# A change to a kernel

A Trainium2 kernel in Tile. Each change is traced through the code before it is run; then its result is given, and at the end why.

## The kernel

This version passes the check below. Parts that the changes do not touch are left out, as marked.

~~~python
from contextlib import ExitStack
import concourse.bass as bass
import concourse.tile as tile
from concourse import mybir
from concourse._compat import with_exitstack
F32 = mybir.dt.float32
F32R = mybir.dt.float32r
BF = mybir.dt.bfloat16
F8 = mybir.dt.float8e4
I32 = mybir.dt.int32
AF = mybir.ActivationFunctionType
ALU = mybir.AluOpType
# ... lines 13 to 19 left out
RCLAMP = 82.0
# ... lines 21 to 34 left out
):
    nc = tc.nc
    N, F = x.shape
    NT = (N + P - 1) // P
# ... lines 39 to 42 left out
    HALF = NT // 2
# ... lines 44 to 47 left out
    WA, WB = NA * P, IW - NA * P
# ... lines 49 to 77 left out
    nc.gpsimd.memset(valid, 1.0)
    nc.gpsimd.affine_select(out=valid, in_=valid, compare_op=ALU.is_gt, fill=0.0, base=LAST,
                            pattern=[[0, 1]], channel_multiplier=-1)
    power = const.tile([P, 8], F32, name="power")
    nc.gpsimd.memset(power, -0.5)
    c1 = const.tile([P, 2, 16], F32, name="c1")
    c1a = const.tile([P, 2, 4], F32, name="c1a")
    iv = ident.rearrange("p (x c) -> p x c", c=8)
    nc.vector.tensor_reduce(c1[:, 0, :], iv[:, :, 0:3], AX.X, ALU.add)
    nc.vector.tensor_reduce(c1[:, 1, :], iv[:, :, 3:6], AX.X, ALU.add)
    nc.vector.tensor_scalar(c1[:, 0, :], c1[:, 0, :], 2.0, None, op0=ALU.mult)
    nc.vector.tensor_scalar(c1[:, 1, :], c1[:, 1, :], -2.0, None, op0=ALU.mult)
    nc.vector.tensor_reduce(c1a, c1.rearrange("p o (k s) -> p o s k", s=4), AX.X, ALU.add)
    wa = {li: const.tile([P, FC, 2 * H], F32, name=f"wa{li}") for li, H in ((2, 8), (3, 4))}
    xsum = const.tile([P, FC, NT], F32, name="xsum")
    rec = const.tile([P, NT, 8], F32, name="rec")
    ctd = dram.tile([NT + 1, NP], BF, name="ctd")
    hd = dram.tile([NP, F], F32, name="hd")
    xid = dram.tile([NP, F], F32, name="xid")
    x2 = dram.tile([NP, F], F32, name="x2")
    x3 = dram.tile([NP, F], F32, name="x3")
    md = dram.tile([NP, NP], F8, name="md")
    mask_at = []
    def load_tile(dst, src, t, eng):
        if src.shape[0] == N and t == NT - 1 and LAST < P:
            nc.gpsimd.memset(dst, 0.0)
            for a, z in _row_pieces(LAST):
                eng.dma_start(out=dst[a:z, :], in_=src[t * P + a:t * P + z, :])
        else:
            eng.dma_start(out=dst, in_=src[t * P:(t + 1) * P, :])
    def store_tile(dst, src, t, eng):
        if dst.shape[0] == N and t == NT - 1 and LAST < P:
            for a, z in _row_pieces(LAST):
                eng.dma_start(out=dst[t * P + a:t * P + z, :], in_=src[a:z, :])
        else:
            eng.dma_start(out=dst[t * P:(t + 1) * P, :], in_=src)
    def load_w(pool, src, name, eng=None):
        t = pool.tile([P, FC, src.shape[1]], F32, name=name)
        (eng or nc.scalar).dma_start(out=t, in_=src.rearrange("(c p) m -> p c m", p=P))
        return t
    def load_wide(t, src, eng):
        for e in range(2):
            eng.dma_start(out=t[:, :, e, :FW], in_=src[:, e * FW:(e + 1) * FW].rearrange("(c p) m -> p c m", p=P))
    def rsqrt(out, var):
# ... lines 122 to 135 stand in the diff
        nc.vector.scalar_tensor_tensor(rs[:, :n, 1], mv[:, :n, 0], -1.0, rs[:, :n, 0],
                                       op0=ALU.mult, op1=ALU.mult)
        for s, y in enumerate(ys):
            nc.scalar.activation(y, y, AF.Identity, bias=rs[:, s, 1:2], scale=rs[:, s, 0:1])
    def finish_steps(pool, xin, layer, t0, n, hbufs=6, eng=nc.sync, xbufs=None, xpool=None, ebufs=None, pinned=False,
                     together=False):
        H, D = layer.H, layer.D
        ys, xs, steps = [], [], []
        def load():
            for t in range(t0, t0 + n):
                xr = xpool.tile([P, F], F32, name="xr", tag="hb") if xpool else \
                    pool.tile([P, F], F32, name="xr", bufs=xbufs)
                h = pool.tile([P, F], F32, name="h", bufs=hbufs)
                load_tile(h, hd, t, eng)
                ys.append(h)
                load_tile(xr, xin, t, nc.sync if layer.li == 2 else nc.gpsimd)
                xs.append(xr)
        def divide(s):
            h = ys[s]
# ... lines 155 to 161 stand in the diff
                ins = nc.scalar.activation(e, h, AF.Exp)
                if pinned and layer.li == 2 and (t0, s) == (2, 0):
                    tc.keep_in_program_order(ins)
                xs.append(e)
        def add(s):
            h, xr = ys[s], xs[s]
            if layer.elu:
                nc.vector.scalar_tensor_tensor(xr, xs[n + s], 1.0, xr, op0=ALU.min, op1=ALU.add)
                nc.vector.scalar_tensor_tensor(h, h, 0.0, xr, op0=ALU.max, op1=ALU.add)
            else:
                nc.vector.tensor_tensor(h, h, xr, op=ALU.add)
        steps.append(load)
        if pinned or together:
            steps += [lambda s=s: divide(s) for s in range(n)] + [lambda s=s: add(s) for s in range(n)]
# ... lines 176 to 182 stand in the diff
        for f in steps:
            f()
        return ys
    class Layer:
        def __init__(self, li, H, elu):
            self.li, self.H, self.D, self.elu = li, H, F // H, elu
            self.HS = H // NS
            self.first_rows = None
            self.vd = dram.tile([NP, F], F32, name=f"v{li}")
            self.rd = dram.tile([H, NP], F32, name=f"r{li}")
        def columns(self, pool):
            H, li = self.H, self.li
            self.dc = pool.tile([P, NT, H], F32, name=f"dc{li}")
        def more_columns(self, pool):
            H, li = self.H, self.li
            self.rc = pool.tile([P, NT, H], F32, name="rc")
            self.qc = pool.tile([P, NT, H], F32, name="qc")
            self.sc = pool.tile([P, NT, H], F32, name="sc")
            self.bi = pool.tile([P, NT, H], F32, name="bi")
        def piece_columns(self, pool):
            HS = self.HS
            self.sden = pool.tile([P, NT, 88 * HS], BF, name="sden")
            nc.gpsimd.memset(self.sden, 0.0)
            self.sm = pool.tile([P, NT, 32 * HS], BF, name="sm")
            nc.gpsimd.memset(self.sm, 0.0)
        def project1(self, pool, ps, xt, t, blocks=False):
            xT = pool.tile([P, FC, P], F32, name="xT")
            if blocks:
                tc.keep_in_program_order(nc.vector.transpose(xT, xt))
            else:
                pt = ps.tile([P, FC, P], F32, name="pt")
                for c in range(FC):
                    nc.tensor.transpose(pt[:, c, :], xt[:, c * P:(c + 1) * P], ident)
                nc.scalar.copy(xT, pt)
            nc.vector.tensor_reduce(xsum[:, :, t], xT, AX.X, ALU.add)
            return xT
        def project2(self, pool, bank, wsb, xT, t):
            H, D = self.H, self.D
            pw = [bank(e) for e in range(2)]
            for c in range(FC):
                for e in range(2):
                    nc.tensor.matmul(pw[e][:, :FW + H], xT[:, c, :], wsb[:, c, e, :], start=c == 0, stop=c == FC - 1)
            nc.scalar.activation(self.dc[:, t, :], pw[1][:, FW:FW + H], AF.Exp, scale=ALPHA)
            vt = pool.tile([P, H, D], F32, name="vt")
            for e in range(2):
                nc.scalar.copy((self.rc, self.qc)[e][:, t, :], pw[e][:, FW:FW + H])
                hs = slice(e * H // 2, (e + 1) * H // 2)
                if self.li == 3 and e:
# ... lines 231 to 238 left out
            for a, z in _row_pieces(n):
                (nc.gpsimd if self.li == 0 else nc.sync).dma_start(out=self.vd[t * P + a:t * P + z, :], in_=vv[a:z, :])
# ... lines 241 to 251 left out
        def prepare(self, *args, **kwargs):
            for f in self.prepare_steps(*args, **kwargs):
                f()
        def prepare_steps(self, pool, half, tag="rr", bufs=2, pinned=False, early=False):
            H = self.H
            ts = slice(half * HALF, (half + 1) * HALF)
            rc, qc, sc, bi = (a[:, ts, :] for a in (self.rc, self.qc, self.sc, self.bi))
            def clamp():
                ins = nc.vector.tensor_scalar(rc, rc, RCLAMP, -RCLAMP, op0=ALU.min, op1=ALU.max)
                if pinned:
                    tc.keep_in_program_order(ins)
                nc.scalar.activation(rc, rc, AF.Exp, scale=ALPHA - 1.0)
            def quad(s0, n):
                t0 = half * HALF + s0
                pr = qp.tile([P, 4 * P], F32, name="pr", tag="q")
                for s in range(n):
                    nc.tensor.transpose(pr[:H, s * P:(s + 1) * P], self.rc[:, t0 + s, :], ident)
                rr = pool.tile([H, 4 * P], F32, name="rr", tag=tag, bufs=bufs)
                nc.scalar.copy(rr[:, :n * P], pr[:H, :n * P])
                (nc.gpsimd if early else nc.sync).dma_start(out=self.rd[:, t0 * P:(t0 + n) * P], in_=rr[:, :n * P])
            def scales():
                nc.scalar.activation(qc, qc, AF.Exp, scale=1.0 - ALPHA)
                ins = nc.vector.tensor_scalar(sc.bitcast(I32), qc.bitcast(I32), 0x7F800000, None,
                                              op0=ALU.bitwise_and)
                if early:
                    tc.keep_in_program_order(ins)
                nc.vector.reciprocal(sc, sc)
                nc.vector.tensor_scalar(sc, sc, STEP, None, op0=ALU.mult)
                nc.vector.scalar_tensor_tensor(bi, qc, -1.0, sc, op0=ALU.mult, op1=ALU.mult)
            quads = [lambda s0=s0, n=n: quad(s0, n) for s0, n in QUADS]
            if early:
                return [lambda: [clamp(), scales()]] + quads
            return [clamp] + quads + [scales]
# ... lines 285 to 287 left out
        def cut_steps(self, pool, half, tag="pc", bufs=1, pinned=False, casts=None):
            H, HS = self.H, self.HS
# ... lines 290 to 293 left out
            def chain(c0):
# ... lines 295 to 301 left out
                ins = cast(pc[:, :, :, c0], dc)
                if pinned and not casts:
                    tc.keep_in_program_order(ins)
                ins = nc.vector.tensor_tensor(rest, dc, pc[:, :, :, c0], op=ALU.subtract)
                if pinned and casts:
                    tc.keep_in_program_order(ins)
# ... lines 308 to 326 left out
        def wide_rows(self, ring, u):
            r_ = ring.pop(0)
            ring.append(r_)
# ... lines 330 to 337 left out
        def weights(self, tp, yp, j, h, rb, i0, lo=0, w=IW, pinned=False):
            t = tp.tile([P, IW], F32, name="t")
            ins = nc.vector.scalar_tensor_tensor(t[:, :w], rb[:, lo:lo + w], self.qc[:, j, h:h + 1],
                                                 mask_at[0](j, i0 + lo, w), op0=ALU.max, op1=ALU.mult)
            if pinned:
                tc.keep_in_program_order(ins)
# ... lines 344 to 347 left out
        def unit(self, pools, half, s, background, aside, final=None, ending=None, following=None):
            H, D, HS = self.H, self.D, self.HS
# ... lines 350 to 359 left out
            def den(j0, ys):
# ... lines 361 to 376 left out
                for j, c, k, e in order:
                    a_, w_ = part(c, e)
                    go(c, j0 + j, k, e, self.sden[:, j0 + j, 88 * k + o:88 * k + o + 32],
                       ys[j][k][:, a_:a_ + w_], w_,
                       s == NS - 1 or final is not None and s > 0)
            late = []
            for j in range(NT):
# ... lines 384 to 387 left out
                ts, ys = zip(*([started.pop(j)] if j in started else
# ... lines 389 to 395 left out
                late.append(ys)
                if j % 4 == 0 and j > 0:
                    for j_ in (j - 4, j - 2):
                        den(j_, [late.pop(0), late.pop(0)])
                if background:
                    background.pop(0)()
                if aside:
                    aside.pop(0)()
# ... lines 404 to 457 left out
            if not by_pe:
                end = half == 1 and s == NS - 1
                dd = dram.tile([P, WA // 32, 2 * NS], F32, name=f"dd{self.li}{half}{s}")
# ... lines 461 to 473 left out
                def place(eng=nc.gpsimd):
                    pes = yp.tile([P, HALF, 2, 2, NS], F32, name="pes", tag="y")
                    held.append(pes)
                    for kk in range(4):
                        q0, nq = (0, NA) if kk < 2 else (NA, HALF - NA)
                        src = dd[32 * kk:32 * kk + 32, :4 * nq].rearrange("i (q m) x -> m i q x", m=4)
                        for m in range(4):
                            ins = eng.dma_start(out=pes[32 * m:32 * m + 32, q0:q0 + nq, kk % 2]
                                                .rearrange("p q o s -> p q (o s)"), in_=src[m])
                            if end and kk + m == 0:
                                tc.keep_in_program_order(ins)
                def finish_sums():
                    pes = held[0]
                    if HS == 1:
                        tc.keep_in_program_order(
                            nc.vector.tensor_tensor(pes[:, :, 0], pes[:, :, 0], pes[:, :, 1], op=ALU.add))
                    for k in range(HS):
                        ins = nc.vector.scalar_tensor_tensor(r_[:, :, k, ss], pes[:, :, k, 0, ss], 2.0, r_[:, :, k, ss],
                                                             op0=ALU.mult, op1=ALU.mult)
                        if HS > 1:
                            tc.keep_in_program_order(ins)
# ... lines 495 to 509 left out
            def sums():
                pe = po[0][:, :2 * HALF * H].rearrange("p (q o h) -> p q o h", q=HALF, o=2) if final else \
                    qp.tile([P, HALF, 2, H], F32, name="pe", tag="q")
                held.append(pe)
# ... lines 514 to 517 left out
            def reciprocals():
                pv = held[0].rearrange("p t o (k s) -> p t o k s", k=HS)
                for k in range(HS):
                    ins = nc.vector.tensor_tensor(r_[:, :, k, ss], pv[:, :, 0, k, ss], rc[:, :, k, ss], op=ALU.mult)
                    if HS == 2:
                        tc.keep_in_program_order(ins)
# ... lines 524 to 526 left out
        def last_unit(self, pools, background, aside, slots):
# ... lines 528 to 537 left out
            for e, (lo, w) in enumerate(((0, WA), (WA, WB))):
# ... lines 539 to 541 left out
                def den(j0, ys):
                    for c in range(2):
                        for j, y in enumerate(ys):
                            if j < 2 or len(ys) == 2:
# ... lines 546 to 558 left out
                for j in range(NT):
# ... lines 560 to 563 left out
                    t, y = started.pop(j) if not e and j in started else self.weights(tp, yp, j, s, rb, IW, lo, w)
# ... lines 565 to 567 left out
                    late.append(y)
                    if j % 4 == 0 and j > 0:
                        ys, late = late[:4], late[4:]
                        if j <= SPARE:
                            den(j - 4, ys)
                        else:
                            den(j - 4, ys[:2])
                            den(j - 2, ys[2:])
                    if background:
                        background.pop(0)()
                    if aside:
                        aside.pop(0)()
# ... lines 580 to 587 left out
                if e == 0:
                    while background:
                        background.pop(0)()
                    while aside:
                        aside.pop(0)()
                    background.extend(jobs)
            return jobs
        def last_jobs(self, e, ob, db, pe, slots):
# ... lines 596 to 601 left out
            def transposed(k):
# ... lines 603 to 608 left out
                takes.append(slots(q0, n, pt, e))
            def sums():
                a = pe if e else qp.tile([P, 512], F32, name="pl", tag="q")
                a = a[:, :2 * nq * NS].rearrange("p (q o h) -> p q o h", q=nq, o=2)
                held.append(a)
# ... lines 614 to 630 left out
        def attention(self, rp, extra=None, aside=(), later=None, final=None, slots=None):
            with tc.tile_pool(name="at_t", bufs=3 * self.HS, reuse_waits="tile") as tp, \
                    tc.tile_pool(name="at_y", bufs=7, reuse_waits="tile") as yp, \
                    tc.tile_pool(name="at_v", bufs=3, reuse_waits="tile") as vp, \
                    tc.tile_pool(name="at_s", bufs=2, reuse_waits="tile") as sp, \
                    tc.tile_pool(name="at_po", bufs=1, space=PSUM, reuse_waits="tile") as po_p:
# ... lines 637 to 650 left out
                while jobs:
                    jobs.pop(0)()
# ... lines 653 to 670 left out
    def unit8(self, pools, n, ring, background, aside, ending=None):
# ... lines 672 to 714 left out
        for j in range(NT):
# ... lines 716 to 725 left out
            t, y = made.pop(j)
# ... lines 727 to 731 left out
            late.append((j, y))
            while len(late) > 1 + (n == 0 and j < 2):
                den(*late.pop(0))
            if background:
                background.pop(0)()
            if aside:
                aside.pop(0)()
        if ending:
            ending(sp)
        den(*late.pop(0))
# ... lines 742 to 773 left out
        if not end:
# ... lines 775 to 777 left out
            def sums():
                pe = qp.tile([P, HALF, 2, 2 * NS], F32, name="pe", tag="q")
                held.append(pe)
# ... lines 781 to 785 left out
            def reciprocals():
# ... lines 787 to 792 left out
                if u.wide:
                    tmp = sp.tile([P, HALF, 2, NS - 1], F32, name="tmp", tag="hb")
                    tc.keep_in_program_order(
                        nc.vector.tensor_tensor(tmp, pv[:, 0, :, :, slots], self.sm0[:, :, :, u.parity, slots], op=ALU.add))
                    nc.vector.tensor_copy(self.sm1[:, :, :, u.parity], pv[:, 1, :, :, 0])
                    parts = (tmp, pv[:, 1, :, :, slots])
# ... lines 799 to 802 left out
                for k in range(2):
                    src = parts[k] if u.wide else pv[:, k, :, :, slots]
                    tc.keep_in_program_order(
# ... lines 806 to 809 left out
        for c in range(2):
            ins = nc.vector.transpose(db[:64, c * (WA // 2):(c + 1) * (WA // 2)], pd[c][:64, :WA // 2])
            if c == 0:
                tc.keep_in_program_order(ins)
# ... lines 814 to 818 left out
        dd = dram.tile([P, WA // 32, 2 * NS], F32, name=f"dd{self.li}")
        nc.sync.dma_start(out=dd, in_=red.rearrange("p b o s -> p b (o s)"))
        held = []
        def place(pool):
            pes = pool.tile([P, HALF, 2, 2, NS], F32, name="pes", tag="pes", bufs=1)
            held.append(pes)
            for kk in range(4):
                q0, nq = (0, NA) if kk < 2 else (NA, HALF - NA)
                src = dd[32 * kk:32 * kk + 32, :4 * nq].rearrange("i (q m) x -> m i q x", m=4)
                for m in range(4):
                    ins = nc.sync.dma_start(out=pes[32 * m:32 * m + 32, q0:q0 + nq, kk % 2]
                                            .rearrange("p q o s -> p q (o s)"), in_=src[m])
                    if kk + m == 0:
                        tc.keep_in_program_order(ins)
        for k in range(2):
            nc.vector.tensor_copy(by_head(rec, k), by_head(self.rc, k))
        def finish_sums():
            pes = held[0]
            for k in range(2):
                r_ = by_head(rec, k)
                ab = [pes[:, :, k, o, slots] for o in range(2)]
                for o in range(2):
                    tc.keep_in_program_order(nc.vector.scalar_tensor_tensor(
# ... lines 842 to 847 left out
    def attention8(self, ring, extra, aside, ending):
        with tc.tile_pool(name="at_t", bufs=3, reuse_waits="tile") as tp, \
                tc.tile_pool(name="at_y", bufs=3, reuse_waits="tile") as yp, \
                tc.tile_pool(name="at_v", bufs=3, reuse_waits="tile") as vp, \
                tc.tile_pool(name="at_s", bufs=2, reuse_waits="tile") as sp, \
                tc.tile_pool(name="at_po", bufs=1, space=PSUM, reuse_waits="tile") as po_p:
# ... lines 854 to 859 left out
            while jobs:
                jobs.pop(0)()
# ... lines 862 to 879 left out
    def mask_steps(pool, pieces, lag, on_act, pinned, ahead=0):
        held = []
        def step(k):
            if k < len(pieces):
                held.append(mask_load(pool, *pieces[k], nc.scalar if k < ahead else nc.sync))
            if k >= lag:
                ins = mask_set(held[k - lag], *pieces[k - lag], on_act=(k - lag) in on_act)
                if pinned:
                    tc.keep_in_program_order(ins)
# ... lines 889 to 906 left out
                nc.tensor.matmul(pn[:, :w_], below, ct[:, :w_], start=True, stop=True)
                nc.vector.tensor_scalar(ct[:, :w_], pn[:, :w_], 128.0, None, op0=ALU.min)
                nc.sync.dma_start(out=ctd[:, i0:i0 + w_], in_=ct[:NT + 1, :w_])
                nb = pool.tile([P, 4 * P], F8, name="nb", tag="hb")
                nc.vector.tensor_scalar(nb[:, :w_], ct[:, :w_], 0.0, None, op0=ALU.is_equal, saturate=False)
                nc.sync.dma_start(out=mask0[P - 1:P, NT - 1, i0:i0 + w_], in_=nb[NT:NT + 1, :w_])
            jobs += [lambda f=counts: f(0, NT), none]
        return jobs
    class MaskTiles:
        FIRST = 2
        def __init__(self):
            self.pools = ExitStack()
            self.tiles = {}
        def start(self):
            self.early = self.pools.enter_context(tc.tile_pool(name="mk_a", bufs=1, side="right", reuse_waits="tile"))
            self.tiles = {j: self.early.tile([P, NP], F8, name=f"mk{j}") for j in range(self.FIRST)}
        def rest(self):
            pool = self.pools.enter_context(tc.tile_pool(name="mk_b", bufs=1, reuse_waits="tile"))
            for j in range(self.FIRST, NT):
                self.tiles[j] = pool.tile([P, NP], F8, name=f"mk{j}")
        def load(self, j, half, eng=nc.sync):
            hs = slice(half * IW, (half + 1) * IW)
            ins = eng.dma_start(out=self.tiles[j][:, hs], in_=md[j * P:(j + 1) * P, hs])
            if eng is nc.sync:
                tc.keep_in_program_order(ins)
        def at(self, j, i, w_):
            return self.tiles[j][:, i:i + w_]
    mask_tiles = MaskTiles()
    def sage(first, first_pool, xin, prev, nxt, wsrc, dst, ring):
        G = 2
        GW = G * P
        blocks = [(b * G, b * GW) for b in range(NT // G)]
        order = [(b, t) for b in range(len(blocks)) for t in range(0, NT, 2)]
        RING, AHEAD, FIRST = 16, 8, 8
        with tc.tile_pool(name="sg_z", bufs=1, reuse_waits="tile") as zp, \
                tc.tile_pool(name="sg_k", bufs=1, reuse_waits="tile") as kpa, \
                tc.tile_pool(name="sg_m", bufs=2, reuse_waits="tile") as mbp, \
                tc.tile_pool(name="sg_c", bufs=3, reuse_waits="tile") as cyp:
            groups = [(b, t) for b in range(NT // G) for t in range(0, NT, 4)]
            carry = {}
            def load_carry():
                b, t = groups.pop(0)
                n = min(4, NT - t)
                cy = cyp.tile([P, 4, GW], BF, name="cy")
# ... lines 951 to 958 stand in the diff
            mbs, pks, pools_k = {}, [], [kpa]
            kts = {}
            def load_block(b, t):
                if t == 0:
                    mbs[b] = mbp.tile([P, NT, GW], F8, name="mb")
                nc.sync.dma_start(out=mbs[b][:, t:t + 2, :], in_=md[t * P:(t + 2) * P, b * GW:(b + 1) * GW]
                                  .rearrange("(t p) i -> p t i", p=P))
            def seed(pool, tag):
                pks[:] = [pool.tile([P, 2, GW], F32, name=f"pk{i}", tag=tag or f"pk{i}") for i in range(2)]
                for pk in pks:
                    nc.tensor.matmul(pk, upto, mbs[0][:, 0:2, :], start=True, stop=True)
            def carry_in(k):
                if k < len(order):
                    b, t = order[k]
                    if t % 4 == 0 and groups:
                        load_carry()
                    nc.scalar.copy(pks[k % 2], carry[b, t // 4 * 4][:, t % 4:t % 4 + 2, :])
            def kept():
                k = len(kts) // 2
                if k == len(order):
                    return
                b, t = order[k]
                if b + 1 < len(blocks):
                    for u in range(0, t, 2)[-1:] if t < NT - 2 else (t - 2, t):
                        load_block(b + 1, u)
                pk, mb = pks[k % 2], mbs[b]
                nc.tensor.matmul(pk, upto, mb[:, t:t + 2, :], start=False, stop=True, skip_group_check=True)
                r = k % RING
                kt = pools_k[r >= FIRST].tile([P, 2, GW], F32R, name=f"kt{r}")
# ... lines 988 to 995 stand in the diff
                    tc.tile_pool(name="sa_ps", bufs=2, space=PSUM, reuse_waits="tile") as ps:
                wn = load_w(wp, wnT, "wn", nc.gpsimd)
                wl = load_w(wp, wlT, "wl", nc.gpsimd)
                blb = wp.tile([P, F], F32, name="blb")
                nc.gpsimd.dma_start(out=blb, in_=bl.to_broadcast([P, F]))
                def step1(xt):
                    pt = ps.tile([P, FC, P], F32, name="pt")
                    for c in range(FC):
                        nc.tensor.transpose(pt[:, c, :], xt[:, c * P:(c + 1) * P], ident)
                    xT = sp.tile([P, FC, P], F32, name="xT")
                    nc.scalar.copy(xT, pt)
                    return xT
                def step2(xt, xT, t):
                    pz = ps.tile([P, F], F32, name="pz")
                    for c in range(FC):
                        nc.tensor.matmul(pz, xT[:, c, :], wn[:, c, :], start=c == 0, stop=c == FC - 1)
                    pi = ps.tile([P, F], F32, name="pi")
                    for c in range(FC):
                        nc.tensor.matmul(pi, xT[:, c, :], wl[:, c, :], start=c == 0, stop=c == FC - 1)
                    nc.scalar.copy(zs(t, 0), pz)
                    nc.vector.tensor_tensor(zs(t, 1), pz, zs(t, 0).bitcast(F32), op=ALU.subtract)
                    xi = sp.tile([P, F], F32, name="xi")
                    nc.vector.tensor_tensor(xi, pi, blb, op=ALU.add)
                    nc.vector.scalar_tensor_tensor(xi, xi, 0.01, xi, op0=ALU.mult, op1=ALU.max)
                    nc.vector.tensor_tensor(xi, xi, xt, op=ALU.add)
                    nc.sync.dma_start(out=xid[t * P:(t + 1) * P, :], in_=xi)
                cr = fp.tile([NT, P], BF, name="cr", bufs=1)
                nc.sync.dma_start(out=cr, in_=ctd[NT:NT + 1, :].rearrange("o (t p) -> (o t) p", p=P))
                cnt = zp.tile([P, 3, NT], F32, name="cnt")
                pend = None
                ahead = first
                for t0 in range(0, NT, 2):
                    ys = ahead
                    if t0 in (6, 10):
                        prev.late.pop(0)(fp)
                    if t0 == 8:
                        cf = fp.tile([NT, P], F32, name="cf", bufs=1)
                        nc.scalar.copy(cf, cr)
                        pt = ps.tile([P, FC, P], F32, name="pt")
                        cb = pt[:, 0, :NT]
                        nc.tensor.transpose(cb, cf, ident[:NT, :NT])
# ... lines 1037 to 1043 stand in the diff
                                           t0 < 6)
                        if pend:
                            step2(*pend)
                        pend = (y, xT, t0 + s)
                        if t0 == NT - 2 * FIRST // 2 - 4 and s == 1:
                            seed(qp, "q")
                            carry_in(0)
                            carry_in(1)
                        if t0 + s >= NT - FIRST - 2 and len(kts) < 2 * FIRST:
                            kept()
                            k = len(kts) // 2
                            if k + 1 < FIRST:
                                carry_in(k + 1)
                    if t0 == 0:
                        step2(*pend)
                        pend = None
                step2(*pend)
            first_pool.close()
            mask_tiles.start()
            ring.append((mask_tiles.early, "rba"))
            with tc.tile_pool(name="sb_w", bufs=1, reuse_waits="tile") as wp, \
                    tc.tile_pool(name="sb_k", bufs=1, reuse_waits="tile") as kpb, \
                    tc.tile_pool(name="sb", bufs=1, reuse_waits="tile") as sp, \
                    tc.tile_pool(name="sb_ps", bufs=1, space=PSUM, reuse_waits="tile") as ps, \
                    tc.tile_pool(name="sb_pk", bufs=1, space=PSUM, reuse_waits="tile") as pkp:
                pools_k.append(kpb)
                wsb = wp.tile([P, FC, 2, FW + nxt.H], F32, name="wsb")
                load_wide(wsb, wsrc, nc.sync)
                def bank(e):
                    return qp.tile([P, 512], F32, name="pw1", tag="q") if e else \
                        ps.tile([P, 512], F32, name="pw0")
                bnb = wp.tile([P, F], F32, name="bnb")
                nc.gpsimd.dma_start(out=bnb, in_=bn.to_broadcast([P, F]))
                seed(pkp, None)
                carry_in(FIRST)
                carry_in(FIRST + 1)
                def output(acc, t):
                    xi = sp.tile([P, F], F32, name="xi")
                    nc.gpsimd.dma_start(out=xi, in_=xid[t * P:(t + 1) * P, :])
                    y = sp.tile([P, F], F32, name="y", bufs=2)
                    nc.vector.scalar_tensor_tensor(y, acc, cnt[:, 1, t:t + 1], bnb, op0=ALU.mult, op1=ALU.add)
                    nc.vector.scalar_tensor_tensor(y, y, 0.01, y, op0=ALU.mult, op1=ALU.max)
                    nc.vector.scalar_tensor_tensor(y, y, cnt[:, 2, t:t + 1], xi, op0=ALU.mult, op1=ALU.add)
                    norm_rows(sp, [y], t)
                    store_tile(dst, y, t, nc.sync)
# ... lines 1089 to 1096 left out
                for b in range(len(blocks)):
                    t0, i0 = blocks[b]
                    for s in range(G):
                        acc = ps.tile([P, F], F32, name="acc", bufs=2)
                        for t in range(NT):
# ... lines 1102 to 1107 left out
                            if jobs and (t == 9 and t0 + s > 1 or t == 21):
                                jobs.pop(0)()
                            if side and t == 14:
                                side.pop(0)()
                        if t0 + s == 0:
                            tc.keep_in_program_order(nc.vector.tensor_copy(
                                wsb[:, :, :, FW:], wa[nxt.li].rearrange("p c (e h) -> p c e h", e=2)))
# ... lines 1115 to 1118 left out
                        def job2(t=t0 + s, held=held):
                            nxt.project2(sp, bank, wsb, held["xT"], t)
                            if t == HALF - 1:
                                side.extend(nxt.prepare_steps(sp, 0, "xT", 1))
                                nxt.first_cut = nxt.cut_steps(mask_tiles.early, 0, "pc", 1, False, False)
                                side.extend((nxt.first_cut.pop(0), nxt.first_cut.pop(0)))
# ... lines 1125 to 1127 left out
                            mask_tiles.load(j, 0, nc.gpsimd)
                        nxt.first_rows = nxt.wide_rows(ring, UNITS[0])
                while jobs:
                    jobs.pop(0)()
                nxt.mean(sp, bank, wsb)
    def third(first):
        with tc.tile_pool(name="col3", bufs=1) as cp:
            rp = mask_tiles.early.tile([P, 2, IW], F32, name="rba")
            L3.columns(cp)
            L3.more_columns(cp)
            sums = ExitStack()
            L3.piece_columns(sums.enter_context(tc.tile_pool(name="more3", bufs=1, side="right")))
            with tc.tile_pool(name="p_w", bufs=1, reuse_waits="tile") as wp, \
                    tc.tile_pool(name="p", bufs=3, reuse_waits="tile") as pp, \
                    tc.tile_pool(name="p_f", bufs=2, reuse_waits="tile") as fp, \
                    tc.tile_pool(name="p_ps", bufs=2, space=PSUM, reuse_waits="tile") as ps:
                wsb = wp.tile([P, FC, 2, FW + L3.H], F32, name="wsb")
                def bank(e):
                    return ps.tile([P, 512], F32, name=f"pw{e}")
                pend = None
                ahead = first
                groups = []
                def load_group(t0):
                    if t0 < NT:
                        groups.append(finish_steps(fp, x2, L2, t0, 2, 10, nc.gpsimd if t0 < 4 else nc.sync, 6,
                                                    pinned=t0 == 2))
                        groups[-1][1].pop(0)()
                load_group(2)
                load_wide(wsb, w3, nc.gpsimd)
                nc.vector.tensor_copy(wsb[:, :, :, FW:], wa[3].rearrange("p c (e h) -> p c e h", e=2))
                load_group(4)
                for t0 in range(0, NT, 2):
                    ys = ahead
                    if t0 in (4, 8):
                        L2.late.pop(0)(fp)
                    load_group(t0 + 6)
                    for s, y in enumerate(ys):
                        t = t0 + s
                        store_tile(x3, y, t, nc.sync)
                        xT = L3.project1(pp, ps, y, t)
                        if s == 0 and groups:
                            ahead, steps = groups.pop(0)
                            for f in steps:
                                f()
                        if pend:
# ... lines 1173 to 1179 stand in the diff
                        L3.project2(pp, bank, wsb, *pend)
                        pend = None
                L3.project2(pp, bank, wsb, *pend)
                L3.mean(pp, bank, wsb)
            with tc.tile_pool(name="f3", bufs=2) as fp, tc.tile_pool(name="f4", bufs=1) as gp:
                g = gp.tile([P, HALF, F], F32, name="g")
                st = gp.tile([P, HALF, 2, 6], F32, name="st4")
                mv = gp.tile([P, HALF, 2], F32, name="mv4")
                rs = gp.tile([P, HALF, 2], F32, name="rs4")
                FB = F - P
                none = lambda: None
                def store(y, t, k):
                    store_tile(out, y, t, (nc.sync, nc.gpsimd)[k % 2])
                def later(s):
                    jobs = []
                    if s == 0:
                        jobs += [none] * 12
                        for t0 in range(0, HALF, 2):
                            ys, steps = finish_steps(fp, x3, L3, t0, min(2, HALF - t0), 2, together=True)
                            def stores(ys=ys, t0=t0):
                                for q, y in enumerate(ys):
                                    store_tile(out, y, t0 + q, nc.sync)
                            jobs += steps + [stores]
                    elif s == 1:
                        jobs.append(lambda: nc.gpsimd.dma_start(
                            out=g[:, :, 2 * P:], in_=x3[HALF * P:, 2 * P:].rearrange("(q p) f -> p q f", p=P)))
                    elif s == 2:
                        jobs += [none] * 4
                        for q0 in range(0, HALF, 2):
                            jobs += first_slots(q0, min(2, HALF - q0))
                    else:
                        jobs += [none] * 12
                        jobs += [lambda q=q: nc.vector.bn_stats(out=st[:, q, 0, :], in_=g[:, q, :FB])
                                 for q in range(HALF)]
                    return jobs
                def first_slots(q0, n):
                    y = g[:, q0:q0 + n, :2 * P]
                    xe = []
                    def divide():
                        xr = fp.tile([P, 2, 2 * P], F32, name="xr")
                        nc.gpsimd.dma_start(out=xr[:, :n], in_=x3[(HALF + q0) * P:(HALF + q0 + n) * P, :2 * P]
                                            .rearrange("(q p) f -> p q f", p=P))
                        for q in range(q0, q0 + n):
                            yq = g[:, q, :2 * P].rearrange("p (h d) -> p h d", d=P)
                            nc.vector.tensor_tensor(yq, yq, rec[:, HALF + q, :2].rearrange("p (h e) -> p h e", e=1)
# ... lines 1225 to 1246 left out
                def scale(q0, n, keep, every):
                    def factors():
                        qs = slice(q0, q0 + n)
                        keep(nc.vector.scalar_tensor_tensor(rs[:, qs, 1], mv[:, qs, 0], -1.0, rs[:, qs, 0],
# ... lines 1251 to 1259 left out
                def slots(q0, n, pt, e):
                    keep = tc.keep_in_program_order if e == 1 else lambda ins: ins
                    qs = slice(q0, q0 + n)
                    if e == 2:
                        return [lambda: rsqrt(rs[:, qs, 0], mv[:, qs, 1])] + \
# ... lines 1265 to 1277 left out
                    def stats(q):
                        keep(nc.vector.bn_stats(out=st[:, q, 1, :], in_=g[:, q, FB:]))
                        keep(nc.vector.bn_aggr(out=mv[:, q, :], in_=st[:, q, :, :]))
                    parts = [divide, exp, add1, add2] + [lambda q=q: stats(q) for q in range(q0, q0 + n)]
                    if e == 1:
                        lasts.append((q0, n, parts))
                    return parts
                lasts = []
                L3.attention(rp, lambda pool, half, s: [lambda: L3.prepare(fp, 1, "xr", 2), lambda: L3.cut(fp, 1, "e", 2)]
                             if (half, s) == (0, 0) else [], later=later, final=final, slots=slots)
                keep = tc.keep_in_program_order
                for _, _, parts in lasts:
                    parts[1]()
                for k, (q0, n, parts) in enumerate(lasts):
                    for f in parts[2:]:
                        f()
                    rsqrt(rs[:, q0:q0 + n, 0], mv[:, q0:q0 + n, 1])
# ... lines 1295 to 1300 left out
    L0, L2, L3 = Layer(0, 8, False), Layer(2, 8, True), Layer(3, 4, True)
    for layer, a in ((L0, xsum), (L2, wa[2])):
        layer.sm1 = a.rearrange("p c x -> p (c x)")[:, :4 * HALF].rearrange("p (t o k) -> p t o k", o=2, k=2)
    fin0 = ExitStack()
    f0 = fin0.enter_context(tc.tile_pool(name="fin0", bufs=1, side="right"))
    with tc.tile_pool(name="mask0", bufs=1, reuse_waits="tile") as mp0, \
            tc.tile_pool(name="col0", bufs=1) as cp, \
            tc.tile_pool(name="at_r0", bufs=1, reuse_waits="tile") as rp:
        ring = [(rp, "rba")]
        mask0 = mp0.tile([P, NT, NP], F8, name="mask")
        mask_at.append(lambda j, i, w_: mask0[:, j, i:i + w_])
# ... lines 1312 to 1314 left out
        with tc.tile_pool(name="p_w", bufs=1, reuse_waits="tile") as wp, \
                tc.tile_pool(name="p", bufs=3, reuse_waits="tile") as pp, \
                tc.tile_pool(name="p_r", bufs=8, reuse_waits="tile") as rw0, \
                tc.tile_pool(name="p_ps", bufs=2, space=PSUM, reuse_waits="tile") as ps:
# ... lines 1319 to 1324 left out
            def load(t):
                xt = pp.tile([P, F], F32, name="xt", bufs=5)
                load_tile(xt, x, t, nc.sync if t < 3 else nc.gpsimd)
                return xt
            def attend(pool, tag, dst, wT, a, k, held):
                H = a.shape[1] // 2
# ... lines 1331 to 1345 left out
            xT = L0.project1(pp, ps, load(0), 0)
            held = {}
            wsb = wp.tile([P, FC, 2, FW + L0.H], F32, name="wsb")
            for k in range(FC):
                attend(pp, "wt", wsb[:, :, :, FW:], w0T, a0, k, held)
            load_wide(wsb, w0, nc.scalar)
            pend = (xT, 0)
            for t in range(1, NT):
                xT = L0.project1(pp, ps, load(t), t)
                L0.project2(pp, bank, wsb, *pend)
                pend = (xT, t)
                for _ in range(2 + (t % 3 == 1) if t < NT - 4 else 7):
                    if msteps:
                        msteps.pop(0)()
                if t == HALF + 1:
                    L0.prepare(pp, 0)
                    L0.cut(pp, 0)
                if t == NT - 6:
                    L0.first_rows = L0.wide_rows(ring, UNITS[0])
            L0.project2(pp, bank, wsb, *pend)
            for f in msteps:
                f()
            L0.mean(pp, bank, wsb)
        def first_jobs(pool, n):
            if n == 0:
                parts, cuts = L0.prepare_steps(f0, 1, "h", 2, True, True), L0.cut_steps(f0, 1, "h", 2, True, False)
                return [lambda: None] * 2 + parts[:1] + cuts + count_jobs(pool, 0) + parts[1:]
            if n == 1:
                return count_jobs(pool, 1)
            if n == 2:
                jobs = []
                for li, wT, a in ((2, w2T, a2), (3, w3T, a3)):
                    held = {}
                    jobs += [lambda k=k, li=li, wT=wT, a=a, held=held:
                             attend(f0, "h", wa[li], wT, a, k, held) for k in range(FC)]
                return jobs
            if n == 3:
                return [lambda t=t: tc.keep_in_program_order(
# ... lines 1384 to 1397 left out
    with tc.tile_pool(name="col2", bufs=1) as cp:
# ... lines 1399 to 1402 left out
        with tc.tile_pool(name="fin2", bufs=1, side="right") as f2:
# ... lines 1404 to 1406 left out
            with tc.tile_pool(name="at_r2", bufs=1, reuse_waits="tile") as rp, \
                    tc.tile_pool(name="more2", bufs=1, reuse_waits="tile") as mp:
                ring.insert(0, (rp, "rbb"))
                L2.piece_columns(mp)
                def second_jobs(pool, n):
                    if n == 0:
                        parts, cuts = L2.prepare_steps(mp, 1, "rr", 1, True, True), L2.cut_steps(mask_tiles.early, 1, "pc", 1, True, True)
                        return [L2.first_cut.pop(), lambda: None] + parts[:1] + cuts + [lambda: None] * 4 + parts[1:]
                    return []
                loads = [(j, 0) for j in range(mask_tiles.FIRST, NT)] + [(j, 1) for j in range(NT)]
                def reload(n):
                    for _ in range(4 if n < (NT - mask_tiles.FIRST) // 4 else 2):
                        if loads:
                            mask_tiles.load(*loads.pop(0))
# ... lines 1421 to 1446 left out
def kernel(**inputs):
# ... lines 1448 to 1451 left out
    for name, a in _layout(inputs).items():
        arrays[f"in_{name}_dram"] = a
        args.append(nc.dram_tensor(f"in_{name}_dram", a.shape, mybir.dt.from_np(a.dtype),
                                   kind="ExternalInput").ap())
    n, f = arrays["in_x_dram"].shape
    args.append(nc.dram_tensor("out_0_dram", (n, f), F32, kind="ExternalOutput").ap())
# ... lines 1458 to 1461 left out
~~~

## The check

Each version is built for the chip and then run in the instruction-level simulator with its race detector on. The run must end, and the outputs must be finite and agree with the reference within bounds. A version can fail by a data race, a semaphore race, a deadlock, NaN or inf, wrong values, a read of memory that it has not written, or a refusal by the build. The simulator fills memory that was never written with NaN and refuses most reads of bytes that still belong to an earlier tile. Tile gives a tile its slot at its first write; tiles of one tag take their slots in the order in which the code first writes them, while other ready work may be reordered; a deadlock over slots is found when the kernel is built. The race detector takes semaphore waits and drains, with what follows from them, as order. Queue order serves between TensorE's matmuls and transposes, except in the row-tile case below; on another engine it does not order a compute instruction's write after an earlier compute instruction's read, whatever the distance. It also counts as data races, when nothing orders them, two engines on one PSUM bank and 32-partition quadrant, reads included; two matmuls from different row tiles of one tiling mode into one bank and quadrant; and two Pool instructions in which different Q7 cores both read or both write the same 16 partitions, the cores being counted from each operand's start partition. A wait on an engine's compute instruction covers its earlier compute instructions. Most reads of SBUF or PSUM bytes last written under another tensor's name are refused, padding included.

## Change 1, to the kernel above

~~~diff
--- before.py
+++ after.py
@@ -122,14 +122,16 @@
         n = out.shape[-1]
         return [nc.gpsimd.tensor_scalar(out, var, LN_EPS, None, op0=ALU.add),
                 nc.gpsimd.tensor_tensor(out, out, power[:, :n], op=ALU.pow)]
-    def norm_rows(pool, ys, t0):
+    def norm_rows(pool, ys, t0, pinned=False):
         n = len(ys)
         st = pool.tile([P, 4, 6], F32, name="st")
         mv = pool.tile([P, 4, 2], F32, name="mv")
         rs = pool.tile([P, 4, 2], F32, name="rs")
         for s, y in enumerate(ys):
             nc.vector.bn_stats(out=st[:, s, :], in_=y)
-            nc.vector.bn_aggr(out=mv[:, s, :], in_=st[:, s, :])
+            ins = nc.vector.bn_aggr(out=mv[:, s, :], in_=st[:, s, :])
+            if pinned:
+                tc.keep_in_program_order(ins)
         rsqrt(rs[:, :n, 0], mv[:, :n, 1])
         if t0 + n == NT:
             nc.vector.tensor_tensor(rs[:, n - 1, 0:1], rs[:, n - 1, 0:1], valid, op=ALU.mult)
@@ -155,7 +157,7 @@
             ins = nc.vector.tensor_tensor(h.rearrange("p (h d) -> p h d", h=H), h.rearrange("p (h d) -> p h d", h=H),
                                           rec[:, t0 + s, :H].rearrange("p (h e) -> p h e", e=1).to_broadcast([P, H, D]),
                                           op=ALU.mult)
-            if pinned and t0 > 2:
+            if pinned:
                 tc.keep_in_program_order(ins)
             if layer.elu:
                 e = pool.tile([P, F], F32, name="e", bufs=ebufs)
@@ -176,7 +178,10 @@
         else:
             for s in range(n):
                 steps += [lambda s=s: divide(s), lambda s=s: add(s)]
-        steps.append(lambda: norm_rows(pool, ys, t0))
+                if t0 == 0 and layer.li != 3:
+                    steps.append(lambda s=s: norm_rows(pool, ys[s:s + 1], t0 + s, layer.li == 2))
+        if t0 or layer.li == 3:
+            steps.append(lambda: norm_rows(pool, ys, t0))
         return ys, steps
     def finish(*a):
         ys, steps = finish_steps(*a)
@@ -951,8 +956,6 @@
                 nc.gpsimd.dma_start(out=cy[:, :n, :], in_=ctd[t:t + n, b * GW:(b + 1) * GW]
                                     .rearrange("(o t) i -> o t i", o=1).to_broadcast([P, n, GW]))
                 carry[b, t] = cy
-            load_carry()
-            load_carry()
             zs_ = [zp.tile([P, HALF, 2, F], F32R, name=f"zs{i}") for i in range(2)]
             def zs(t, c):
                 return zs_[t // HALF][:, t % HALF, c, :]
@@ -988,8 +991,6 @@
                 nc.vector.scalar_tensor_tensor(kt, pk, NEIGHBOURS, mb[:, t:t + 2, :],
                                                op0=ALU.is_le, op1=ALU.mult)
                 kts[b, t], kts[b, t + 1] = kt[:, 0, :], kt[:, 1, :]
-            for t in range(0, NT, 2):
-                load_block(0, t)
             with tc.tile_pool(name="sa_w", bufs=1, reuse_waits="tile") as wp, \
                     tc.tile_pool(name="sa", bufs=2, reuse_waits="tile") as fp, \
                     tc.tile_pool(name="sa_t", bufs=2, reuse_waits="tile") as sp, \
@@ -1037,7 +1038,13 @@
                         nc.vector.tensor_scalar(cnt[:, 0, :], cb, NEIGHBOURS, 1.0, op0=ALU.min, op1=ALU.max)
                         nc.vector.reciprocal(cnt[:, 1, :], cnt[:, 0, :])
                         nc.vector.tensor_scalar(cnt[:, 2, :], cb, 0.0, None, op0=ALU.is_gt)
+                    if t0 == 6:
+                        load_carry()
+                        load_carry()
                     for s, y in enumerate(ys):
+                        for t in range(2 * (t0 + s - 6), 2 * (t0 + s - 4), 2):
+                            if 0 <= t < NT and t0 < NT // 2:
+                                load_block(0, t)
                         xT = step1(y)
                         if s == 0 and t0 + 2 < NT:
                             ahead = finish(fp, xin, prev, t0 + 2, 2, 6, nc.sync if t0 else nc.gpsimd, None, None, None,
@@ -1173,7 +1180,11 @@
                             L3.project2(pp, bank, wsb, *pend)
                         pend = (xT, t)
                         if t == HALF + 1:
-                            L3.prepare(pp, 0)
+                            parts = L3.prepare_steps(pp, 0)
+                            parts.pop(0)()
+                        if t == HALF + 2:
+                            for f in parts:
+                                f()
                             L3.first_rows = L3.rows(rp, 0, 0)
                             L3.cut(pp, 0, "pc", 1, False, True)
                     if t0 == 0:
~~~

### Trace

1. The hunks, in order.
   - `norm_rows` gains `pinned`, which pins each `bn_aggr`. Tiles `st`, `mv`, `rs`.
   - `divide` pins for every pinned group, so t0 == 2 is now included.
   - For t0 == 0 and li != 3, the steps normalise one row tile right after its `add`. Other groups keep one `norm_rows`.
   - The two early `load_carry()` calls are gone (tag `cy`, 3 slots).
   - The loop loading all of block 0 of the mask (tag `mb`, 2 slots, `[P, NT, GW]` F8) is gone.
   - In `sage`'s projection loop, two `load_carry()` calls run at t0 == 6, and block 0 is loaded piecewise by a `range` in t0 + s.
   - In `third`, `L3.prepare(pp, 0)` is split: first step at HALF + 1, the rest at HALF + 2.

2. `norm_rows` with one row: `ys[s:s + 1]` gives n = 1, and `st[:, 0, :]` is written by `bn_stats` before `bn_aggr` reads it. `rs[:, :1, 0]` comes from `mv[:, :1, 1]`. The scale loop then reads `rs[:, 0, 1:2]` and `rs[:, 0, 0:1]`, both just written. The test `t0 + n == NT` sees 1 or 2, so the `valid` multiply stays off. Apart from n = 1 the operands stay those of the old call, so legality is unchanged.

3. Does any t0 == 0 group lose its normalisation? The new append sits in the `else` of `if pinned or together`, so a pinned t0 == 0 group with li 0 or 2 would get none. The printed pinned call is `pinned=t0 == 2`, and the printed `together=True` is for L3, which takes the last `if`. The calls that build `first` are in left out lines. Nothing printed triggers the gap.

4. Split prepare in `third`: without `early`, `prepare_steps` returns `[clamp] + quads + [scales]`. At t = HALF + 1, `parts.pop(0)()` runs clamp and its Exp over tiles 0..HALF-1 of `rc`. At t = HALF + 2 the quads and scales run, then `L3.rows` and `L3.cut`. `parts` is a local of the same function and survives the step to the next t. `rd` is still written before `rows` is called. This closes.

5. The pinned `divide` at t0 == 2: inputs are h, `rec` and its output is h in place, all SBUF. The following Exp is already pinned for `(t0, s) == (2, 0)` and follows its divide in code order, so the two pins agree. How other pinned instructions surround them depends partly on left out lines; no cycle shows in the printed ones.

6. `load_carry` at t0 == 6: `groups.pop(0)` gives (0, 0) and (0, 4). First use is `carry_in(0)` at t0 == NT - 12. The size must fit the guards. `jobs` tests t == 21 inside `range(NT)`, `min(4, NT - t)` suggests a count not divisible by 4, and `min(2, HALF - t0)` an odd HALF; NT = 26, HALF = 13 fits. Then seed runs at t0 == 14, after the carry loads. `carry_in(0)` pops (0, 8), a third `cy`, which fits three slots. This closes.

7. Block 0 mask loads. With u = t0 + s, the loop is `range(2 * (u - 6), 2 * (u - 4), 2)`: two values, 2u - 12 and 2u - 10, while the start moves by only 2 per u.
   - u = 0: -12, -10, none. u = 4: -4, -2, none.
   - u = 5 (t0 = 4): -2 skipped, 0 passes, `load_block(0, 0)` creates an `mb`.
   - u = 6: 0 and 2. t == 0 creates a second `mb` and rebinds `mbs[0]`.
   - u = 7: 2, 4. u = 8: 4, 6. u = 9: 6, 8. u = 10: 8, 10.
   - u = 11 (t0 = 10 < 13): 10, 12.
   - u = 12: 12, 14. u = 13: 14, 16. u = 14: t0 = 14 fails `t0 < NT // 2`.

8. Are the duplicates harmful? The abandoned first `mb` is written only at 0:2 and has no reader. The second takes the other of two slots. Block 1's `mb` reuses the first slot, which can be released after its DMA. Repeated DMAs to the same bytes carry equal data, and Tile tracks write after write with semaphores. No race there.

9. Is every piece of block 0 loaded? `load_block(0, t)` moves tiles t and t + 1. The largest t reached is 16, so `mbs[0][:, 0:18, :]` is written. Pieces t = 18, 20, 22, 24 are missing. The removed loop covered `range(0, NT, 2)`. The other printed loader, in `kept`, calls `load_block(b + 1, u)`, never block 0.

10. Does the conclusion hang on NT = 26? For general even NT the last permitted u is about NT/2 (NT/2 when NT/2 is odd, NT/2 - 1 when even), so the last t is 2u - 10, that is NT - 10 or NT - 12. Either way the last pieces stay unloaded. For NT = 26 it is 16, matching step 7.

11. Who reads the missing part first? `kept` starts at u >= NT - FIRST - 2 = 16 and runs while `len(kts) < 16`, once per tile: k = 0 at u = 16, k = 7 at u = 23 with t = 14 (loaded). The later calls go on with k = 8, t = 16 (loaded), and k = 9, t = 18. There `nc.tensor.matmul(pk, upto, mb[:, t:t + 2, :], start=False, ...)` reads `mb[:, 18:20, :]`, and `scalar_tensor_tensor(kt, pk, NEIGHBOURS, mb[:, t:t + 2, :])` reads the same. With b = 0, `mb` is `mbs[0]`, the second tile, whose bytes 18*256 onwards per partition have no writer under its name.

12. What does that read meet? Bytes of `sg_m` either belonged to tiles of earlier phases, whose reading is refused, or were never written and hold NaN. Both are an unwritten read. It does not depend on schedule.

13. Weighing. The certain fault is the incomplete load of mask block 0: pieces up to 16 are loaded and `kept` needs 18 onwards on every schedule. The pinned-order changes could at most deadlock in the build, and the printed code shows no cycle. NaN in the output is the next alternative, if the slot's bytes were never used before; the read itself comes first. The forecast is a read of memory not written by its tile.

Verdict before the run: it reads memory that it has not written, or goes out of bounds (chance of passing: 3 in 100).

### Result

The version read memory that it had not written, or went out of bounds.

~~~text
RuntimeError: Attempt to read data for sbuf tensor mb_7367 (id: 889) accessed memory that's potentially conflicting with
  - t_6965 (line 727, id: 822)
~~~

## Trying a fix

Steps 9, 11 and 12 found this fault: `mb_7367` (id 889) is the block 0 mask tile that `kept` reads past its loaded pieces, where `t_6965` (line 727, id 822) lay before. A repair must issue every piece once, in one `mb`, before `seed`.

~~~diff
--- before.py
+++ after.py
@@ -1043,5 +1043,5 @@
                         load_carry()
                     for s, y in enumerate(ys):
-                        for t in range(2 * (t0 + s - 6), 2 * (t0 + s - 4), 2):
+                        for t in range(4 * (t0 + s - 6), 4 * (t0 + s - 5), 2):
                             if 0 <= t < NT and t0 < NT // 2:
                                 load_block(0, t)
~~~

With the NT = 26 of the trace, t0 + s = 6 to 12 now issue pieces 0 and 2, 4 and 6, up to 24; 26 is filtered out. Each piece comes once, in one `mb`, before `seed` at t0 = 14, s = 1. No tile or space is added, and the stray `mb` disappears. The remaining risk is a fault that the refused read hid, in the new pins, the row-wise normalisation or the split of `prepare`; it looks small. Chance of passing: 88 in 100.

The patched version passed the check.

The run confirms that the patch cures the fault; it was not run on a chip. It adds no order and gives up nothing of the change, whose other hunks no run tested alone. "must issue every piece once, in one `mb`, before `seed`" asks too much: `seed` reads only `mbs[0][:, 0:2, :]`, later pieces need only precede their reads in `kept`, and step 8 found repeats harmless.

## Why change 1 failed

The rule that decides the case is the check's: most reads of SBUF or PSUM bytes last written under another tensor's name are refused, and the message shows that this one is. Before the change, `for t in range(0, NT, 2)` issued all of block 0 ahead of the projection loop, so no reader could outrun it. On a chip (not run), stale bytes would act as the mask, so the code itself implies harm.

The trace in hindsight. The deciding steps 7, 9 and 11 hold: the last pieces of block 0 are not loaded, and `kept` reads them. Step 6 took NT = 26, a size that is not printed; for even NT step 10 removed that dependence from the conclusion that the last pieces stay unloaded. Of step 12's two possibilities, the message settles for bytes of an earlier tile. Step 3 overlooked a printed pinned call: the `finish` call in `sage` passes `t0 < 6` as `pinned`, for the groups that start at 2, 4 and 6. None of them starts at 0, so that call does not open the gap. Step 3's possible missing normalisation and step 5's pins rested on left-out lines. The patched version keeps those lines and the split `prepare` of step 4 unchanged, and none of them makes the check fail. Step 8's duplicate loads and abandoned `mb` vanish in the patched version; the message does not blame them.

To carry over. When one bulk load loop is spread over the trips of another loop, list every index the new range and its guard issue, and compare the union with the old range, and what is issued before each reader with what that reader takes. If the index which creates the tile is issued again, check that every piece that is still read is loaded into the new tile.
